# A change to a kernel

A Trainium2 kernel in raw Bass. Each change is traced through the code before it is run; then its result is given, and at the end why.

## The inputs

From the reference program:

~~~python
kernel_name = 'mk_adj_preln_d4_adj_r2_6800c9'
~~~

The reference program's inputs, by name, type and shape:

~~~text
x: float32 [64, 128, 128]
adj: float32 [64, 128, 128]
nodemask: float32 [64, 128]
L0_gnn_weight: float32 [5, 128, 128]
L0_gnn_w_ih: float32 [384, 128]
L0_gnn_w_hh: float32 [384, 128]
L0_gnn_b_ih: float32 [384]
L0_gnn_b_hh: float32 [384]
L1_gnn_theta: float32 [128, 128]
L1_gnn_W_h: float32 [128, 128]
L1_gnn_W_t: float32 [128, 128]
L1_gnn_b_t: float32 [128]
L2_gnn_W1: float32 [5, 128, 256]
L2_gnn_b1: float32 [5, 256]
L2_gnn_W2: float32 [5, 256, 128]
L2_gnn_b2: float32 [5, 128]
L2_gnn_fusion_w: float32 [5]
L3_gnn_W: float32 [128, 128]
L3_gnn_b: float32 [128]
~~~

## The kernel

This version passes the check below. Parts that the changes do not touch are left out, as marked.

~~~python
import concourse.bass as bass
from concourse import mybir
from contextlib import ExitStack
LN_EPS = 1e-5
QUAD = 4
QUADS = 4
LAYERS = 5
GROUP_RUNS = [[(0, 25)], [(0, 9)], [(0, 1), (9, 15)], [(6, 9), (12, 15)], [(3, 6), (9, 12)]]
GROUP_GRAPHS = [4, 8, 16, 16, 16]
ZONE = 25
def graph_stack(nc, x, adj, nodemask, conv_w, w_ih, w_hh, b_ih, b_hh, theta, W_h, W_t, b_t,
                W1, b1, W2, b2, fusion_w, W3, b3, out):
    f32, f32r = mybir.dt.float32, mybir.dt.float32r
    ALU, ACT, AX = mybir.AluOpType, mybir.ActivationFunctionType, mybir.AxisListType
    B, N, D = x.shape
    RG = QUAD * QUADS
    HALF = RG // 2
    ROUNDS = B // RG
    STEPS = LAYERS * QUADS
    PRODUCED = STEPS + QUADS
# ... lines 21 to 24 left out
    TILES = [(g, t * G, G, G * SIZE[g]) for g, G in enumerate(GROUP_GRAPHS) for t in range(RG // G)]
    TILES.sort(key=lambda tile: tile[1] + tile[2])
    NT = len(TILES)
    ctx = ExitStack()
    with ctx:
# ... lines 30 to 32 left out
        ident = sb("ident", [128, 128])
        neg_half, neg_one, eps_ln, eps_deg = (sb(n, [128, RG]) for n in ("neg_half", "neg_one", "eps_ln", "eps_deg"))
        top_ones = sb("top_ones", [128, 128])
        gmask = [sb(f"gmask{g}", [128, GROUP_GRAPHS[g]]) for g in range(NG)]
        mask_nat = sb("mask_nat", [B, 128])
        w3T = sb("w3T", [128, 128])
# ... lines 39 to 44 left out
        bt_bc, b3_bc = sb("bt_bc", [128, 128]), sb("b3_bc", [128, 128])
# ... lines 46 to 51 left out
        x_res = sb("x_res", [128, RG, 128])
        edge = sb("edge", [128, RG, 128])
        adjT = sb("adjT", [128, RG, 128])
        adjTI = sb("adjTI", [128, RG, 128])
# ... lines 56 to 59 left out
        norm1, dis, dis_mask = sb("norm1", [128, RG]), sb("dis", [128, RG]), sb("dis_mask", [128, RG])
# ... lines 61 to 66 left out
        xn = sb("xn", [128, RG, 128])
        hT = sb("hT", [128, RG, 128])
# ... lines 69 to 74 left out
        gr, gz, rh, pre, gn, hd, zd = ([sb(f"{n}{i}", [128, 512]) for i in range(2)]
# ... lines 76 to 83 left out
        normT = sb("normT", [128, NT, 128])
        packed = sb("packed", [128, NT, 128])
        sup1 = sb("sup1", [128, 2, E])
        hid = sb("hid", [128, 2, EH, 128])
# ... lines 88 to 94 stand in the diff
        bank += [ctx.enter_context(nc.psum_tensor(f"bank{i}", [128, 512], f32)) for i in (6, 7)]
        T_BANK, G_BANK, R_BANK, Z_BANK, H_BANK, I_BANK, A_BANK, B_BANK = bank
        sem = {n: ctx.enter_context(nc.semaphore(n)) for n in (
            "weights_loaded", "late_weights_loaded", "x_loaded", "adj_loaded", "rows_loaded", "stored",
# ... lines 99 to 114 left out
        for L in range(4):
            for n in ("stats", "mv", "var", "pow", "rstd", "xn", "turned", "h"):
                sem[f"ln{L}_{n}"] = ctx.enter_context(nc.semaphore(f"ln{L}_{n}"))
        def cols(q):
            return slice(q * QUAD, (q + 1) * QUAD)
        def per_graph(t, q):
            return t[:, cols(q)].unsqueeze(2).to_broadcast([128, QUAD, 128])
        def per_quad(t):
            return t[:].unsqueeze(1).to_broadcast([128, QUAD, 128])
        def quad(t):
            return t.rearrange("p (b d) -> p b d", b=QUAD)
        def turns(stages, units=QUADS):
            def turn_of(turn):
                for n in reversed(range(len(stages))):
                    if 0 <= turn - n < units and stages[n]:
                        stages[n](turn - n)
            return [lambda turn=turn: turn_of(turn) for turn in range(units + len(stages) - 1)]
        def pipelined(stages, units=QUADS):
            for turn in turns(stages, units):
                turn()
        def middle_layers(second_layer, turn_zone, grouped):
            begun = {ENDS: (), ENDS + 1: (0,), ENDS + 2: (1,), ENDS + 3: range(2, len(grouped))}
            for t in range(3, ENDS + QUADS):
                second_layer[t]()
                if t >= ENDS:
                    if turn_zone:
# ... lines 141 to 159 stand in the diff
                     for ra in range(len(GROUP_RUNS[g])) for ca in range(len(GROUP_RUNS[g]))]
        block = ctx.enter_context(nc.Block())
        @block.sync
        def _(sp):
# ... lines 164 to 176 left out
            def load_x(r):
                for b in range(0, RG, HALF):
                    sp.dma_start(x_in[:, b:b + HALF], x[bass.ds(r * RG + b, HALF)].rearrange("b n d -> n b d")
                                 ).then_inc(sem["x_loaded"], 16)
# ... lines 181 to 187 left out
            sp.dma_start(bih[:], b_ih.rearrange("(g c) -> c g", g=3)).then_inc(w, 16)
            sp.dma_start(bhh[:], b_hh.rearrange("(g c) -> c g", g=3)).then_inc(w, 16)
            sp.dma_start(fw[:], fusion_w.partition_broadcast(128)).then_inc(w, 16)
# ... lines 191 to 193 left out
            for i, t in enumerate((theta, W_h, W_t)):
                sp.dma_start(wl1[:, i * 128:(i + 1) * 128], t).then_inc(w, 16)
            sp.dma_start(bt_bc[:], b_t.partition_broadcast(128)).then_inc(w, 16)
            sp.dma_start(b3_bc[:], b3.partition_broadcast(128)).then_inc(w, 16)
            sp.dma_start(w1_sb[:], W1.rearrange("g d e -> d g e")).then_inc(w, 16)
            for g in range(NG):
# ... lines 200 to 227 stand in the diff
                for j in range(QUAD):
                    last = nc.tensor.transpose(dst[:, j * 128:(j + 1) * 128], adj_in[:, q * QUAD + j, :], ident[:])
# ... lines 230 to 233 left out
            def turn_first_norm(r, q):
                pe.wait_ge(sem["ln0_xn"], r * QUADS + q + 1)
# ... lines 236 to 242 stand in the diff
                pe.wait_ge(sem["adjT_ready"], r * QUADS + QUADS)
                pe.wait_ge(sem["blocks_ready"], r + 1)
                for k, (g, b0, G, n) in enumerate(TILES):
                    half, at = BLOCK_AT[k]
                    last = nc.tensor.transpose((A_BANK, B_BANK)[half][0:n, at:at + n], blocks[0:n, k, 0:n], ident[0:n, 0:n])
                last.then_inc(sem["blocks_turned"], 1)
            def turn_h(new, s):
                pe.wait_ge(sem["h_new"], new)
# ... lines 251 to 253 left out
            def aggregate(step, s):
                pe.wait_ge(sem["hn_ready"], step + 1)
                for j in range(QUAD):
                    last = nc.tensor.matmul(G_BANK[:, j * 128:(j + 1) * 128], hn[s % 2][:, j, :],
                                            edge[:, s * QUAD + j, :], start=True, stop=True)
                last.then_inc(sem["g_made"], 1)
            def split_matmul(dst, w_hi, w_lo, m_hi, m_lo, start, stop):
# ... lines 261 to 267 stand in the diff
                pe.wait_ge(sem["h_lo_new"], steps + n + 1)
                pe.wait_ge(sem["hb_ready"], steps + n + 1)
                split_matmul(H_BANK, whh_hi[:, 2, :], whh_lo[:, 2, :], h_hi[s][:], h_lo[s][:], True, True).then_inc(sem["gates_h"], 1)
                pe.wait_ge(sem["r_ready"], steps + n + 1)
# ... lines 272 to 277 stand in the diff
                ch, cl = wc_hi[:, layer, :], wc_lo[:, layer, :]
                split_matmul(R_BANK, ch[:, 0:128], cl[:, 0:128], g_hi[k][:], g_lo[k][:], False, True).then_inc(sem["gates_r"], 1)
                pe.wait_ge(sem["pre_ready"], steps + n + 1)
                split_matmul(I_BANK, ch[:, 256:384], cl[:, 256:384], g_hi[k][:], g_lo[k][:], True, True).then_inc(sem["gates_n"], 1)
# ... lines 282 to 286 left out
            pe.wait_ge(sem["h_new"], QUADS)
# ... lines 288 to 295 left out
            nc.tensor.transpose(bank[5][:, 256:256 + B], mask_nat[:], ident[0:B, 0:B]).then_inc(sem["w_turned"], 1)
            pe.wait_ge(sem["w_turned_read"], 1)
            for l in range(LAYERS):
                fold = nc.tensor.matmul(bank[(0, 1, 6, 7, 2)[l]][:, 0:384], convT[:, l, :],
# ... lines 300 to 306 stand in the diff
                    if q:
                        pe.wait_ge(sem[f"ln{L}_h"], quads + q)
                    for j in range(QUAD):
                        last = nc.tensor.transpose(dst[:, j * 128:(j + 1) * 128], xn[:, q * QUAD + j, :], ident[:])
                    last.then_inc(sem[f"ln{L}_turned"], 1)
                def turn_out(q):
                    pe.wait_ge(sem["h_new"], r * PRODUCED + STEPS + q + 1)
# ... lines 314 to 347 left out
                def l1_aggregate(q):
# ... lines 349 to 353 left out
                    for j in range(QUAD):
                        last = nc.tensor.matmul(G_BANK[:, j * 128:(j + 1) * 128], adjT[:, q * QUAD + j, :],
                                                f_hom[:, q % 2, j * 128:(j + 1) * 128], start=True, stop=True)
                    last.then_inc(sem["l1_agg"], 1)
                second_layer = turns([turn_out, None, lambda q: turn_norm(1, q, T_BANK), l1_linear, l1_aggregate,
# ... lines 359 to 375 stand in the diff
                    for j in range(QUAD):
                        b = q * QUAD + j
                        last = nc.tensor.transpose(T_BANK[:, b * ZONE:(b + 1) * ZONE], xn[0:ZONE, b, :],
                                                   ident[0:ZONE, 0:ZONE])
                    last.then_inc(sem["zone_turned"], 1)
                tiles = snap(pe, r * NT)
                def l2_support(k):
                    g, b0, G, n = TILES[k]
                    pe.wait_ge(sem["packed_ready"], tiles + k + 1)
                    nc.tensor.matmul(R_BANK[0:n, 0:E], packed[:, k, 0:n], w1_sb[:, g, :],
                                     start=True, stop=True).then_inc(sem["l2_sup1"], 1)
                def l2_hidden(k):
# ... lines 388 to 393 left out
                def l2_support2(k):
                    g, b0, G, n = TILES[k]
                    pe.wait_ge(sem["l2_hid_read"], tiles + k + 1)
# ... lines 397 to 400 left out
                def l2_conv2(k):
                    g, b0, G, n = TILES[k]
                    pe.wait_ge(sem["l2_sup2_read"], tiles + k + 1)
                    if k:
# ... lines 405 to 447 stand in the diff
                i = 0 if L == 0 else 1
                if graphs[0] == 0:
                    act.wait_ge(sem[f"ln{L}_rstd"], r * QUADS + q + 1)
                for j in graphs:
                    b = q * QUAD + j
                    last = nc.scalar.activation(dst[0:parts, j, :], src[0:parts, b, :], ACT.Relu,
                                                bias=shift[i][0:parts, b:b + 1], scale=rstd[i][0:parts, b:b + 1])
                if graphs[-1] == QUAD - 1:
# ... lines 456 to 462 stand in the diff
                                     ).then_inc(sem["adjT_ready"], 1)
            def read_blocks(r, tiles):
                if tiles[0] == 0:
# ... lines 466 to 478 left out
            def step_of(steps, n, following=True, early=(), late=()):
# ... lines 480 to 494 left out
                act.wait_ge(sem["pre_ready"], steps + n + 2)
# ... lines 496 to 498 left out
            for q in range(QUADS):
                first_h(0, q)
            act.wait_ge(sem["wc_made"], 1)
            for l in range(LAYERS):
# ... lines 503 to 509 stand in the diff
                    nc.scalar.activation(hT[:, cols(q), :], quad(T_BANK[:, :]), ACT.Copy).then_inc(sem[f"ln{L}_h"], 1)
                def l1_read_linear(q):
# ... lines 512 to 515 left out
                    nc.scalar.activation(f_hom[:, k, :], R_BANK[:], ACT.Copy).then_inc(sem["l1_f_hom"], 1)
                    act.wait_ge(sem["l1_gate_lin"], quads + q + 1)
                    nc.scalar.activation(gate_th[k][:], Z_BANK[:], ACT.Tanh, scale=0.5).then_inc(sem["l1_gate"], 1)
                def l1_exp(q):
# ... lines 520 to 525 left out
                    nc.scalar.activation(ex[k][:], quad(neg[k][:, :]), ACT.Exp, scale=-1.0).then_inc(sem["l1_exp"], 1)
                second_layer = turns([None, lambda q: norm_relu(1, r, q, x_res, xn[:, cols(q), :]),
                                      lambda q: turned_norm(1, q), l1_read_linear, None, l1_exp, None,
                                      lambda q: norm_relu(2, r, q, x_res, xn[:, cols(q), :], ZONE)])
# ... lines 530 to 543 stand in the diff
                for k in range(STEPS):
                    step_of(r * STEPS, k, k + 1 < STEPS, early[k], late[k])
                    if k >= 17:
                        second_layer[k - 17]()
                def pack_zone(q):
# ... lines 549 to 560 left out
                tiles = snap(act, r * NT)
                def read_support(k):
                    n = TILES[k][3]
                    act.wait_ge(sem["l2_sup1"], tiles + k + 1)
                    nc.scalar.activation(sup1[0:n, k % 2, :], R_BANK[0:n, 0:E], ACT.Copy).then_inc(sem["l2_sup1_read"], 1)
                def read_hidden(k):
                    g, b0, G, n = TILES[k]
                    act.wait_ge(sem["l2_hid"], tiles + k + 1)
                    for e in range(EH):
                        last = nc.scalar.activation(hid[:, k % 2, e, 0:n], Z_BANK[:, e * 128:e * 128 + n], ACT.Relu,
# ... lines 571 to 590 stand in the diff
            nc.gpsimd.memset(neg_one[:], -1.0)
            nc.gpsimd.memset(eps_ln[:], LN_EPS)
# ... lines 593 to 595 left out
            nc.gpsimd.memset(ident[:], 0.0).then_inc(sem["cleared"], 1)
# ... lines 597 to 602 left out
            pool.sem_inc(sem["stored"], 16)
            for n in ("hb_ready", "r_ready", "z_ready", "pre_ready"):
                pool.sem_inc(sem[n], 1)
            def power(L, r, q):
                c, i = cols(q), 0 if L == 0 else 1
                pool.wait_ge(sem[f"ln{L}_mv"], r * QUADS + q + 1)
                nc.gpsimd.tensor_tensor(var_eps[i][:, c], mv[i][:, c, 1], eps_ln[:, c], ALU.add)
                nc.gpsimd.tensor_tensor(neg_mean[i][:, c], mv[i][:, c, 0], neg_one[:, c], ALU.mult).then_inc(sem[f"ln{L}_var"], 1)
                pool.wait_ge(sem[f"ln{L}_var"], r * QUADS + q + 1)
                nc.gpsimd.tensor_tensor(rstd[i][:, c], var_eps[i][:, c], neg_half[:, c], ALU.pow).then_inc(sem[f"ln{L}_pow"], 1)
                pool.wait_ge(sem[f"ln{L}_pow"], r * QUADS + q + 1)
                nc.gpsimd.tensor_tensor(shift[i][:, c], neg_mean[i][:, c], rstd[i][:, c], ALU.mult).then_inc(sem[f"ln{L}_rstd"], 1)
            def group_power(r):
                pool.wait_ge(sem["group_safe"], r + 1)
                nc.gpsimd.tensor_tensor(deg_pow[:], deg_safe[:], neg_half[:, 0:NT], ALU.pow).then_inc(sem["group_pow"], 1)
            def low_half(new, s):
                pool.wait_ge(sem["h_hi_new"], new + 1)
                nc.gpsimd.tensor_tensor(h_lo[s][:], h[s][:], h_hi[s][:].bitcast(f32), ALU.subtract).then_inc(sem["h_lo_new"], 1)
            for q in range(QUADS):
# ... lines 622 to 628 stand in the diff
                def add_identity(q):
                    pool.wait_ge(sem["adjT_ready"], quads + q + 1)
                    nc.gpsimd.tensor_tensor(adjTI[:, cols(q), :], adjT[:, cols(q), :],
                                            per_quad(ident), ALU.add).then_inc(sem["adjTI_made"], 1)
                def second_layer_degrees():
                    pool.wait_ge(sem["degs"], r * QUADS + QUADS)
                    nc.gpsimd.tensor_tensor(degs1[:], deg1[:], eps_deg[:], ALU.add)
                    nc.gpsimd.tensor_scalar(degs3[:], deg3[:], 1.0, 1e-8, ALU.add, ALU.add).then_inc(sem["degs_eps"], 1)
                    pool.wait_ge(sem["degs_eps"], r + 1)
                    nc.gpsimd.tensor_tensor(norm1[:], degs1[:], neg_half[:], ALU.pow).then_inc(sem["norm1_ready"], 1)
                def last_layer_degrees():
                    nc.gpsimd.tensor_tensor(dis[:], degs3[:], neg_half[:], ALU.pow).then_inc(sem["dis_ready"], 1)
                    pool.wait_ge(sem["dis_ready"], r + 1)
                    nc.gpsimd.tensor_tensor(dis_mask[:], dis[:], mask_r[:], ALU.mult).then_inc(sem["norms"], 1)
                def scale_adjT(q):
                    pool.wait_ge(sem["norm1_ready"], r + 1)
                    nc.gpsimd.tensor_tensor(adjT[:, cols(q), :], adjT[:, cols(q), :], per_graph(norm1, q),
                                            ALU.mult).then_inc(sem["adjT_scaled"], 1)
                def scale_adjTI(q):
                    pool.wait_ge(sem["adjTI_made"], quads + q + 1)
                    nc.gpsimd.tensor_tensor(adjTI[:, cols(q), :], adjTI[:, cols(q), :], per_graph(dis, q),
                                            ALU.mult).then_inc(sem["adjTI_scaled"], 1)
                def clear_fused():
                    nc.gpsimd.memset(fused[:], 0.0).then_inc(sem["fused_zero"], 1)
                second_layer = turns([lambda q: power(1, r, q), None, None, None, None, None,
# ... lines 654 to 669 stand in the diff
                    if k < STEPS - QUADS:
                        low_half(r * STEPS + (QUADS + k), k % QUADS)
                    for piece in beside[k]:
# ... lines 673 to 686 stand in the diff
                i = 0 if L == 0 else 1
# ... lines 688 to 690 left out
            def mean_variance(L, r, q, parts=128):
                i = 0 if L == 0 else 1
                dve.wait_ge(sem[f"ln{L}_stats"], r * QUADS + q + 1)
                pause(dve, "dve_passed")
                for j in range(QUAD):
                    last = nc.vector.bn_aggr(mv[i][0:parts, q * QUAD + j, :], stats[i][0:parts, q * QUAD + j, :])
                last.then_inc(sem[f"ln{L}_mv"], 1)
            def norm_stats(L, r, q, src, parts=128):
                graph_stats(L, q, src, parts)
                mean_variance(L, r, q, parts)
            def edges(r, q):
                if q == 0:
                    dve.wait_ge(sem["adj_loaded"], r * 32 + 32)
                nc.vector.tensor_scalar(edge[:, cols(q), :], adj_in[:, cols(q), :], 0.0, None,
                                        ALU.not_equal).then_inc(sem["edge_ready"], 1)
            def degrees_abs(q):
                nc.vector.tensor_reduce(out=deg1[:, cols(q)], in_=adj_in[:, cols(q), :], op=ALU.add, axis=AX.X,
                                        apply_absolute_value=True)
            def degrees(r, q):
                nc.vector.tensor_reduce(out=deg3[:, cols(q)], in_=adj_in[:, cols(q), :], op=ALU.add, axis=AX.X
                                        ).then_inc(sem["degs"], 1)
                if q == QUADS - 1:
                    dve.wait_ge(sem["degs"], r * QUADS + QUADS)
                    dve.sem_inc(sem["adj_in_free"], 1)
# ... lines 715 to 724 left out
            def group_norms(r):
                dve.wait_ge(sem["group_pow"], r + 1)
                nc.vector.tensor_tensor(dinv[:], deg_pow[:], deg_some[:], ALU.mult).then_inc(sem["group_sum"], 1)
                dve.wait_ge(sem["group_sum"], 3 * r + 3)
# ... lines 729 to 745 left out
            def split_h(new, s):
                dve.wait_ge(sem["h_new"], new + 1)
                nc.vector.tensor_copy(h_hi[s][:], h[s][:]).then_inc(sem["h_hi_new"], 1)
# ... lines 749 to 752 left out
            def step_of(steps, new, n, following=True, beside=()):
# ... lines 754 to 772 left out
                nc.vector.scalar_tensor_tensor(h[s][:], zd[k][:], 0.5, gn[k][:], ALU.mult, ALU.add).then_inc(sem["h_new"], 1)
# ... lines 774 to 809 left out
            dve.wait_ge(sem["dve_setup"], 2)
# ... lines 811 to 817 stand in the diff
                        dve.wait_ge(sem["x_loaded"], r * 32 + 64)
                    graph_stats(0, q, x_in)
                def l1_residual(q):
# ... lines 821 to 831 left out
                    norm_stats(1, r, q, x_res)
                def l1_gate(q):
                    k = q % 2
# ... lines 835 to 841 stand in the diff
                                            ).then_inc(sem["l1_agg_n"], 1)
# ... lines 843 to 853 left out
                def l1_finish(q):
                    k = q % 2
                    dve.wait_ge(sem["l1_exp"], quads + q + 1)
                    nc.vector.scalar_tensor_tensor(gated[k][:], mix[k][:], 0.0, ex[k][:, :, :].rearrange("p b d -> p (b d)"),
                                                   ALU.max, ALU.add).then_inc(sem["l1_elu"], 1)
                    dve.wait_ge(sem["l1_elu"], quads + q + 1)
                    nc.vector.scalar_tensor_tensor(x_res[:, cols(q), :], quad(gated[k][:, :]), -1.0, x_res[:, cols(q), :],
                                                   ALU.add, ALU.add).then_inc(sem["l1_out"], 1)
# ... lines 862 to 879 stand in the diff
                    for piece in after[k]:
                        piece()
                tiles = snap(dve, r * NT)
                def read_support2(k):
                    n = TILES[k][3]
                    dve.wait_ge(sem["l2_sup2"], tiles + k + 1)
                    nc.vector.tensor_copy(sup2[0:n, k % 2, :], H_BANK[0:n, 0:128]).then_inc(sem["l2_sup2_read"], 1)
                def add_group(k):
                    g, b0, G, n = TILES[k]
                    dve.wait_ge(sem["l2_conv2"], tiles + k + 1)
                    nc.vector.tensor_scalar(conv2[:, k % 2, 0:n], I_BANK[:, 0:n], b2_sb[:, g:g + 1], 0.0,
                                            ALU.add, ALU.max).then_inc(sem["l2_conv2_read"], 1)
                    dve.wait_ge(sem["l2_conv2_read"], tiles + k + 1)
                    if k:
                        dve.wait_ge(sem["l2_added"], tiles + k)
# ... lines 895 to 897 left out
                    for a, b in GROUP_RUNS[g]:
                        dst = fused[:, a:b, b0:b0 + G]
                        last = nc.vector.scalar_tensor_tensor(
                            dst, conv2[:, k % 2, m0 * G:(m0 + b - a) * G].rearrange("d (n b) -> d n b", b=G),
                            fshare[:, g:g + 1], dst, ALU.mult, ALU.add)
# ... lines 903 to 930 stand in the diff
def kernel(**inputs):
# ... lines 932 to 945 left out
~~~

## The check

Each version is built for the chip and then run in the instruction-level simulator with its race detector on. The run must end, and the outputs must be finite and agree with the reference within bounds. A version can fail by a data race, a semaphore race, a deadlock, NaN or inf, wrong values, a read of memory that it has not written, or a refusal by the build. The simulator fills memory that was never written with NaN and refuses most reads of bytes that still belong to an earlier tile.

## Change 1, to the kernel above

~~~diff
--- before.py
+++ after.py
@@ -88,7 +88,8 @@
         sup2 = sb("sup2", [128, 2, 128])
         conv2 = sb("conv2", [128, 2, 128])
         fused = sb("fused", [128, ZONE, RG])
-        y, scaled = zd, hd
+        y = [hT[:, q * QUAD:(q + 1) * QUAD, :] for q in range(QUADS)]
+        scaled = [packed[:, 4 * i:4 * i + QUAD, :] for i in range(2)]
         bank = [ctx.enter_context(nc.psum_tensor(f"bank{i}", [128, 512], f32)) for i in range(2)]
         quad_bank = ctx.enter_context(nc.psum_tensor("quad_bank", [128, 4, 512], f32))
         bank += [quad_bank[:, i, :] for i in range(4)]
@@ -141,19 +142,26 @@
                         turn_zone(t - ENDS)
                     for u in begun[t]:
                         grouped[u]()
+        def both(first, second):
+            def work():
+                first()
+                second()
+            return work
         def pause(engine, passed):
             engine.sem_inc(sem[passed], 1)
         def snap(engine, value):
             return value if isinstance(value, int) else engine.snap(value)
         def every_round(engine, work):
-            with engine.Fori(0, ROUNDS - 1) as r:
-                work(r, True)
-            work(ROUNDS - 1, False)
+            work(0, False, True)
+            with engine.Fori(1, ROUNDS - 1) as r:
+                work(r, True, True)
+            work(ROUNDS - 1, True, False)
         BLOCK_AT, used = [], [0, 0]
         for _, _, _, n in TILES:
             half = 0 if used[0] + n <= 512 else 1
             BLOCK_AT.append((half, used[half]))
             used[half] += n
+        LAST_LAYER_STEPS = 11
         ENDS = 7
         N_EARLY, N_LATE = 8, 13
         row_loads = [(g, t, ra, ca) for g in range(NG) for t in range(RG // GROUP_GRAPHS[g])
@@ -200,28 +208,35 @@
                 sp.dma_start(w2_sb[:, g], W2[g].rearrange("(k e) d -> e k d", k=EH)).then_inc(w, 16)
             sp.dma_start(b2_sb[:], b2.rearrange("g d -> d g")).then_inc(w, 16)
             sp.dma_start(b1_sb[:], b1.rearrange("g (k e) -> e g k", k=EH)).then_inc(w, 16)
-            def round_of_transfers(r, following):
+            def store_round(done):
+                for q in range(QUADS):
+                    sp.wait_ge(sem["out_ready"], done * QUADS + (q + 1 - QUADS))
+                    sp.dma_start(out[bass.ds(done * RG + (q * QUAD - RG), QUAD)].rearrange("b n d -> n b d"),
+                                 x_res[:, cols(q), :]).then_inc(sem["stored"], 16)
+            def round_of_transfers(r, before, following):
+                if following:
+                    sp.wait_ge(sem["ln0_xn"], r * QUADS + QUADS)
+                    load_x(r + 1)
+                if before:
+                    store_round(r)
                 sp.wait_ge(sem["stored"], r * (16 * QUADS) + 16)
                 for b in range(0, RG, HALF):
                     sp.dma_start(x_res[:, b:b + HALF], x[bass.ds(r * RG + b, HALF)].rearrange("b n d -> n b d")
                                  ).then_inc(sem["x_res_loaded"], 16)
                 if following:
-                    sp.wait_ge(sem["ln0_xn"], r * QUADS + QUADS)
-                    load_x(r + 1)
                     sp.wait_ge(sem["adj_in_free"], 2 * r + 2)
                     load_adjacency(r + 1)
                     sp.wait_ge(sem["rows_free"], r + 1)
                     load_rows(r + 1)
-                for q in range(QUADS):
-                    sp.wait_ge(sem["out_ready"], r * QUADS + q + 1)
-                    sp.dma_start(out[bass.ds(r * RG + q * QUAD, QUAD)].rearrange("b n d -> n b d"),
-                                 x_res[:, cols(q), :]).then_inc(sem["stored"], 16)
             every_round(sp, round_of_transfers)
+            store_round(ROUNDS)
             sp.wait_ge(sem["stored"], 16 + 16 * QUADS * ROUNDS)
         @block.tensor
         def _(pe):
-            def turn_adjacency(r, q):
+            def turn_adjacency(r, q, before):
                 dst = (A_BANK, B_BANK)[q % 2]
+                if before and q < 2:
+                    pe.wait_ge(sem["l3_y" if q == 0 else "l3_scaled"], r * QUADS)
                 pe.wait_ge(sem["adj_loaded"], r * 32 + 32)
                 if q >= 2:
                     pe.wait_ge(sem["adjT_ready"], r * QUADS + q - 1)
@@ -236,7 +251,7 @@
                 if q >= 2:
                     pe.wait_ge(sem["h_new"], r * PRODUCED + q - 1)
                 for j in range(QUAD):
-                    last = nc.tensor.transpose((H_BANK, I_BANK)[q % 2][:, j * 128:(j + 1) * 128],
+                    last = nc.tensor.transpose((A_BANK, B_BANK)[q % 2][:, j * 128:(j + 1) * 128],
                                                xn0[:, q * QUAD + j, :], ident[:])
                 last.then_inc(sem["ln0_turned"], 1)
             def turn_blocks(r):
@@ -261,7 +276,7 @@
                 nc.tensor.matmul(dst[:], w_hi, m_hi, start=start, stop=False)
                 nc.tensor.matmul(dst[:], w_lo, m_hi, start=False, stop=False)
                 return nc.tensor.matmul(dst[:], w_hi, m_lo, start=False, stop=stop)
-            def step_of(steps, new, n, following=True):
+            def step_of(steps, new, n, following=True, middle=None):
                 s, layer, k = n % QUADS, n // QUADS, n % 2
                 if following:
                     turn_h(new + n + 2, (n + 1) % QUADS)
@@ -272,6 +287,8 @@
                 split_matmul(R_BANK, whh_hi[:, 0, :], whh_lo[:, 0, :], h_hi[s][:], h_lo[s][:], True, False)
                 pe.wait_ge(sem["z_ready"], steps + n + 1)
                 split_matmul(Z_BANK, whh_hi[:, 1, :], whh_lo[:, 1, :], h_hi[s][:], h_lo[s][:], True, False)
+                if middle:
+                    middle()
                 pe.wait_ge(sem["g_lo_ready"], steps + n + 1)
                 if following:
                     aggregate(steps + n + 1, (n + 1) % QUADS)
@@ -300,7 +317,55 @@
                                         wihT[:, :, :].rearrange("e g c -> e (g c)"), start=True, stop=True)
             fold.then_inc(sem["wc_made"], 1)
             pe.wait_ge(sem["setup_done"], 1)
-            def round_of_products(r, following):
+            def last_layer(done):
+                middle, after = [None] * STEPS, [None] * STEPS
+                def number(q):
+                    return done * QUADS + (q + 1 - QUADS)
+                def back(q):
+                    if q == 0:
+                        pe.wait_ge(sem["l2_added"], done * NT)
+                    else:
+                        pe.wait_ge(sem["l2_out"], number(q - 1))
+                    for j in range(QUAD):
+                        last = nc.tensor.transpose(A_BANK[0:ZONE, j * 128:(j + 1) * 128], fused[:, :, q * QUAD + j], ident[:])
+                    last.then_inc(sem["l2_back"], 1)
+                def turn(q):
+                    pe.wait_ge(sem["ln3_xn"], number(q))
+                    if q:
+                        pe.wait_ge(sem["ln3_h"], number(q - 1))
+                    for j in range(QUAD):
+                        last = nc.tensor.transpose(B_BANK[:, j * 128:(j + 1) * 128], xn[:, q * QUAD + j, :], ident[:])
+                    last.then_inc(sem["ln3_turned"], 1)
+                def linear(q):
+                    pe.wait_ge(sem["ln3_h"], number(q))
+                    if q:
+                        pe.wait_ge(sem["l3_y"], number(q - 1))
+                    else:
+                        pe.wait_ge(sem["l2_out"], number(QUADS - 1))
+                    for j in range(QUAD):
+                        nc.tensor.matmul(A_BANK[:, j * 128:(j + 1) * 128], hT[:, q * QUAD + j, :], w3T[:],
+                                         start=True, stop=False)
+                        last = nc.tensor.matmul(A_BANK[:, j * 128:(j + 1) * 128], top_ones[:], b3_bc[:],
+                                                start=False, stop=True)
+                    last.then_inc(sem["l3_lin"], 1)
+                def aggregate_last(q):
+                    pe.wait_ge(sem["l3_y"], number(q))
+                    if q:
+                        pe.wait_ge(sem["l3_scaled"], number(q - 1))
+                    else:
+                        pe.wait_ge(sem["adjTI_scaled"], number(QUADS - 1))
+                        pe.wait_ge(sem["ln3_h"], number(QUADS - 1))
+                    for j in range(QUAD):
+                        last = nc.tensor.matmul(B_BANK[:, j * 128:(j + 1) * 128], adjTI[:, q * QUAD + j, :], y[q][:, j, :],
+                                                start=True, stop=True)
+                    last.then_inc(sem["l3_agg"], 1)
+                for q in range(QUADS):
+                    after[q] = lambda q=q: back(q)
+                    middle[3 + q] = lambda q=q: turn(q)
+                    after[4 + q] = lambda q=q: linear(q)
+                    middle[7 + q] = lambda q=q: aggregate_last(q)
+                return middle, after
+            def round_of_products(r, before, following):
                 quads = snap(pe, r * QUADS)
                 def turn_norm(L, q, dst):
                     pe.wait_ge(sem[f"ln{L}_xn"], quads + q + 1)
@@ -359,17 +424,19 @@
                                       None, None, None])
                 pe.wait_ge(sem["h_new"], r * PRODUCED + QUADS)
                 pe.wait_ge(sem["edge_ready"], quads + QUADS)
+                if before:
+                    pe.wait_ge(sem["l2_conv2_read"], r * NT)
                 turn_h(r * PRODUCED + 1, 0)
                 aggregate(r * STEPS, 0)
-                beside = [None] * STEPS
+                middle, after = last_layer(r) if before else ([None] * STEPS, [None] * STEPS)
                 for q in range(QUADS):
-                    beside[1 + q] = lambda q=q: turn_adjacency(r, q)
-                beside[15] = lambda: turn_blocks(r)
-                beside[17:] = second_layer[0:3]
+                    after[10 + q] = lambda q=q: turn_adjacency(r, q, before)
+                after[15] = lambda: turn_blocks(r)
+                after[17:] = second_layer[0:3]
                 for k in range(STEPS):
-                    step_of(r * STEPS, r * PRODUCED, k, following=k + 1 < STEPS)
-                    if beside[k]:
-                        beside[k]()
+                    step_of(r * STEPS, r * PRODUCED, k, k + 1 < STEPS, middle[k])
+                    if after[k]:
+                        after[k]()
                 def turn_zone(q):
                     pe.wait_ge(sem["ln2_xn"], quads + q + 1)
                     pause(pe, "pe_passed")
@@ -405,43 +472,17 @@
                         pe.wait_ge(sem["l2_conv2_read"], tiles + k)
                     nc.tensor.matmul(I_BANK[:, 0:n], sup2[0:n, k % 2, :], normT[0:n, k, 0:n],
                                      start=True, stop=True).then_inc(sem["l2_conv2"], 1)
-                middle_layers(second_layer, turn_zone, turns([l2_support, l2_hidden, l2_support2, l2_conv2], NT))
-                pe.wait_ge(sem["l2_added"], tiles + NT)
-                def l3_back(q):
-                    if q >= 2:
-                        pe.wait_ge(sem["l2_out"], quads + q - 1)
-                    for j in range(QUAD):
-                        last = nc.tensor.transpose((A_BANK, B_BANK)[q % 2][0:ZONE, j * 128:(j + 1) * 128],
-                                                   fused[:, :, q * QUAD + j], ident[:])
-                    last.then_inc(sem["l2_back"], 1)
-                def l3_linear(q):
-                    pe.wait_ge(sem["ln3_h"], quads + q + 1)
-                    if q:
-                        pe.wait_ge(sem["l3_y"], quads + q)
-                    for j in range(QUAD):
-                        nc.tensor.matmul(G_BANK[:, j * 128:(j + 1) * 128], hT[:, q * QUAD + j, :], w3T[:],
-                                         start=True, stop=False)
-                        last = nc.tensor.matmul(G_BANK[:, j * 128:(j + 1) * 128], top_ones[:], b3_bc[:],
-                                                start=False, stop=True)
-                    last.then_inc(sem["l3_lin"], 1)
-                def l3_aggregate(q):
-                    pe.wait_ge(sem["l3_y"], quads + q + 1)
-                    if q == 0:
-                        pe.wait_ge(sem["l2_out"], quads + QUADS)
-                        pe.wait_ge(sem["adjTI_scaled"], quads + QUADS)
-                    if q >= 2:
-                        pe.wait_ge(sem["out_ready"], quads + q - 1)
-                    for j in range(QUAD):
-                        last = nc.tensor.matmul((A_BANK, B_BANK)[q % 2][:, j * 128:(j + 1) * 128],
-                                                adjTI[:, q * QUAD + j, :], y[q % 2][:, j * 128:(j + 1) * 128],
-                                                start=True, stop=True)
-                    last.then_inc(sem["l3_agg"], 1)
-                def turn_norms(q):
-                    turn_norm(3, q, T_BANK)
-                    if following:
-                        turn_first_norm(r + 1, q)
-                pipelined([l3_back, None, turn_norms, l3_linear, l3_aggregate])
+                grouped = turns([l2_support, l2_hidden, l2_support2, l2_conv2], NT)
+                if following:
+                    for q in range(QUADS):
+                        grouped[4 + q] = both(grouped[4 + q], lambda q=q: turn_first_norm(r + 1, q))
+                middle_layers(second_layer, turn_zone, grouped)
             every_round(pe, round_of_products)
+            middle, after = last_layer(ROUNDS)
+            for k in range(LAST_LAYER_STEPS):
+                for piece in (middle[k], after[k]):
+                    if piece:
+                        piece()
         @block.scalar
         def _(act):
             def norm_relu(L, r, q, src, dst, parts=128, graphs=range(QUAD)):
@@ -456,7 +497,7 @@
                     last.then_inc(sem[f"ln{L}_xn"], 1)
             def first_h(r, q):
                 act.wait_ge(sem["ln0_turned"], r * QUADS + q + 1)
-                nc.scalar.activation(h[q][:], (H_BANK, I_BANK)[q % 2][:], ACT.Copy).then_inc(sem["h_new"], 1)
+                nc.scalar.activation(h[q][:], (A_BANK, B_BANK)[q % 2][:], ACT.Copy).then_inc(sem["h_new"], 1)
             def read_adjacency(r, q):
                 act.wait_ge(sem["adj_turned"], r * QUADS + q + 1)
                 nc.scalar.activation(adjT[:, cols(q), :], quad((A_BANK, B_BANK)[q % 2][:, :]), ACT.Copy
@@ -503,7 +544,24 @@
                 nc.scalar.activation(wc_hi[:, l, :], bank[(0, 1, 6, 7, 2)[l]][:, 0:384], ACT.Copy).then_inc(sem["wc_hi_made"], 1)
             act.wait_ge(sem["dve_setup"], 1)
             nc.scalar.activation(fexp[:], fw[:], ACT.Exp, bias=fmax[:]).then_inc(sem["fexp_done"], 1)
-            def round_of_activations(r, following):
+            def last_layer(done):
+                early, late = [()] * STEPS, [()] * STEPS
+                def normalise(q, graphs):
+                    norm_relu(3, done - 1, q, x_res, xn[:, cols(q), :], graphs=graphs)
+                def read_norm(q):
+                    act.wait_ge(sem["ln3_turned"], done * QUADS + (q + 1 - QUADS))
+                    nc.scalar.activation(hT[:, cols(q), :], quad(B_BANK[:, :]), ACT.Copy).then_inc(sem["ln3_h"], 1)
+                def read_linear(q):
+                    act.wait_ge(sem["l3_lin"], done * QUADS + (q + 1 - QUADS))
+                    nc.scalar.activation(y[q], quad(A_BANK[:, :]), ACT.Copy).then_inc(sem["l3_y"], 1)
+                for q in range(QUADS):
+                    early[2 + q] += (lambda q=q: normalise(q, range(0, 2)),)
+                    late[3 + q] = (lambda q=q: read_norm(q),)
+                    early[5 + q] += (lambda q=q: read_linear(q),)
+                for q in range(QUADS):
+                    late[2 + q] += (lambda q=q: normalise(q, range(2, 4)),)
+                return early, late
+            def round_of_activations(r, before, following):
                 quads = snap(act, r * QUADS)
                 def turned_norm(L, q):
                     act.wait_ge(sem[f"ln{L}_turned"], quads + q + 1)
@@ -530,14 +588,14 @@
                 turned_h(r * STEPS, 0)
                 aggregate_hi(r * STEPS, 0)
                 turned_h(r * STEPS + 1, 1)
-                early, late = [()] * STEPS, [()] * STEPS
+                early, late = last_layer(r) if before else ([()] * STEPS, [()] * STEPS)
                 for q in range(QUADS):
-                    early[2 + q] = (lambda q=q: read_adjacency(r, q),)
+                    early[11 + q] += (lambda q=q: read_adjacency(r, q),)
                 if following:
                     for b in range(RG):
                         def norm_graph(q=b // QUAD, j=b % QUAD):
                             norm_relu(0, r + 1, q, x_in, xn0[:, cols(q), :], graphs=[j])
-                        (late if b % 2 else early)[6 + b // 2] = (norm_graph,)
+                        (late if b % 2 else early)[7 + b // 2] += (norm_graph,)
                 for i in range(3):
                     part = range(NT * i // 3, NT * (i + 1) // 3)
                     (late if i % 2 else early)[16 + i // 2] = (lambda part=part: read_blocks(r, part),)
@@ -571,20 +629,16 @@
                                                     bias=b1_sb[:, g, e:e + 1])
                     last.then_inc(sem["l2_hid_read"], 1)
                 act.wait_ge(sem["late_weights_loaded"], 16 * N_LATE)
-                middle_layers(second_layer, pack_zone, turns([read_support, read_hidden, None, None], NT))
-                def normalise(q):
-                    norm_relu(3, r, q, x_res, xn[:, cols(q), :])
-                def read_norms(q):
-                    turned_norm(3, q)
-                    if following:
-                        first_h(r + 1, q)
-                def l3_read_linear(q):
-                    act.wait_ge(sem["l3_lin"], quads + q + 1)
-                    if q >= 2:
-                        act.wait_ge(sem["l3_agg"], quads + q - 1)
-                    nc.scalar.activation(y[q % 2][:], G_BANK[:], ACT.Copy).then_inc(sem["l3_y"], 1)
-                pipelined([None, normalise, read_norms, l3_read_linear])
+                grouped = turns([read_support, read_hidden, None, None], NT)
+                if following:
+                    for q in range(QUADS):
+                        grouped[5 + q] = both(grouped[5 + q], lambda q=q: first_h(r + 1, q))
+                middle_layers(second_layer, pack_zone, grouped)
             every_round(act, round_of_activations)
+            early, late = last_layer(ROUNDS)
+            for k in range(LAST_LAYER_STEPS):
+                for piece in early[k] + late[k]:
+                    piece()
         @block.gpsimd
         def _(pool):
             nc.gpsimd.memset(neg_half[:], -0.5)
@@ -622,7 +676,7 @@
                 power(0, 0, q)
             for q in range(QUADS):
                 low_half(q, q)
-            def round_of_small_work(r, following):
+            def round_of_small_work(r, before, following):
                 quads = snap(pool, r * QUADS)
                 def mask_of_round():
                     nc.gpsimd.tensor_copy(mask_r[:], mask_all[:, bass.ds(r * RG, RG)]).then_inc(sem["mask_round"], 1)
@@ -654,16 +708,16 @@
                                       lambda q: power(2, r, q)])
                 beside = [()] * STEPS
                 for q in range(QUADS):
+                    if before:
+                        beside[q] = (lambda q=q: power(3, r - 1, q),)
                     if following:
-                        beside[q] = (lambda q=q: power(0, r + 1, q),)
-                    beside[4 + q] = (lambda q=q: add_identity(q),)
-                beside[8] = (mask_of_round, lambda: group_power(r), second_layer_degrees)
-                beside[9] = (last_layer_degrees,)
-                beside[10] = (lambda: scale_adjT(0),)
-                beside[11] = tuple(lambda q=q: scale_adjT(q) for q in (1, 2, 3))
-                beside[12] = tuple(lambda q=q: scale_adjTI(q) for q in (0, 1))
-                beside[13] = tuple(lambda q=q: scale_adjTI(q) for q in (2, 3))
-                beside[14] = (clear_fused,)
+                        beside[4 + q] = (lambda q=q: power(0, r + 1, q),)
+                    beside[11 + q] = (lambda q=q: add_identity(q), lambda q=q: scale_adjT(q))
+                beside[8] = (mask_of_round, lambda: group_power(r))
+                beside[9] = (second_layer_degrees,)
+                if before:
+                    beside[10] = (lambda: pool.wait_ge(sem["out_ready"], r * QUADS),)
+                beside[15] = (clear_fused,)
                 for k in range(3):
                     beside[17 + k] = (second_layer[k],)
                 for k in range(STEPS):
@@ -673,14 +727,15 @@
                         piece()
                 for turn in second_layer[3:]:
                     turn()
+                last_layer_degrees()
                 if following:
-                    pipelined([lambda q: power(3, r, q), None, None,
-                               lambda q: low_half(r * STEPS + (STEPS + q), q)])
-                    pool.wait_ge(sem["out_ready"], quads + QUADS)
-                else:
                     for q in range(QUADS):
-                        power(3, r, q)
+                        low_half(r * STEPS + (STEPS + q), q)
+                for q in range(QUADS):
+                    scale_adjTI(q)
             every_round(pool, round_of_small_work)
+            for q in range(QUADS):
+                power(3, ROUNDS - 1, q)
         @block.vector
         def _(dve):
             def graph_stats(L, q, src, parts=128):
@@ -811,7 +866,28 @@
             nc.vector.reciprocal(finv[:], fsum[:]).then_inc(sem["dve_setup"], 1)
             dve.wait_ge(sem["dve_setup"], 3)
             nc.vector.tensor_scalar(fshare[:], fexp[:], finv[:], None, ALU.mult)
-            def round_of_elementwise(r, following):
+            def last_layer(done):
+                after = [()] * STEPS
+                def grouped_residual(q):
+                    dve.wait_ge(sem["l2_back"], done * QUADS + (q + 1 - QUADS))
+                    nc.vector.tensor_tensor(x_res[0:ZONE, cols(q), :], quad(A_BANK[:, :])[0:ZONE],
+                                            x_res[0:ZONE, cols(q), :], ALU.add).then_inc(sem["l2_out"], 1)
+                    dve.wait_ge(sem["l2_out"], done * QUADS + (q + 1 - QUADS))
+                    norm_stats(3, done - 1, q, x_res)
+                def finish(q):
+                    dve.wait_ge(sem["l3_agg"], done * QUADS + (q + 1 - QUADS))
+                    if q == 0:
+                        dve.wait_ge(sem["norms"], done)
+                    nc.vector.tensor_tensor(scaled[q % 2], quad(B_BANK[:, :]), per_graph(dis_mask, q),
+                                            ALU.mult).then_inc(sem["l3_scaled"], 1)
+                    dve.wait_ge(sem["l3_scaled"], done * QUADS + (q + 1 - QUADS))
+                    nc.vector.scalar_tensor_tensor(x_res[:, cols(q), :], scaled[q % 2], 0.0, x_res[:, cols(q), :],
+                                                   ALU.max, ALU.add).then_inc(sem["out_ready"], 1)
+                for q in range(QUADS):
+                    after[q] = (lambda q=q: grouped_residual(q),)
+                    after[7 + q] = (lambda q=q: finish(q),)
+                return after
+            def round_of_elementwise(r, before, following):
                 quads = snap(dve, r * QUADS)
                 def next_stats(q):
                     if q == 0:
@@ -835,7 +911,6 @@
                     het = (H_BANK, I_BANK)[k]
                     if q == 0:
                         dve.wait_ge(sem["norm1_ready"], r + 1)
-                        dve.wait_ge(sem["norms"], r + 1)
                     dve.wait_ge(sem["l1_gate"], quads + q + 1)
                     dve.wait_ge(sem["l1_agg"], quads + q + 1)
                     nc.vector.tensor_tensor(quad(agg_n[k][:, :]), quad(G_BANK[:, :]), per_graph(norm1, q), ALU.mult
@@ -862,18 +937,20 @@
                     dve.wait_ge(sem["l1_out"], quads + q + 1)
                     norm_stats(2, r, q, x_res, ZONE)
                 second_layer = turns([l1_residual, None, None, None, l1_gate, None, l1_finish, None])
-                gap, after = [()] * STEPS, [()] * STEPS
+                gap, after = [()] * STEPS, last_layer(r) if before else [()] * STEPS
                 for q in range(QUADS):
+                    if not before:
+                        gap[q], after[q] = (lambda q=q: degrees_abs(q),), (lambda q=q: degrees(r, q),)
                     if following:
-                        gap[q], after[q] = (lambda q=q: next_stats(q),), (lambda q=q: mean_variance(0, r + 1, q),)
-                    gap[4 + q], after[4 + q] = (lambda q=q: degrees_abs(q),), (lambda q=q: degrees(r, q),)
+                        gap[4 + q] = (lambda q=q: next_stats(q),)
+                        after[4 + q] += (lambda q=q: mean_variance(0, r + 1, q),)
                 gap[8] = (lambda: group_degrees(r),)
-                after[9] = (lambda: group_norms(r),)
+                after[9] += (lambda: group_norms(r),)
                 for half in range(2):
                     gap[10 + half] = (lambda half=half: group_blocks(r, half),)
                     gap[12 + half] = (lambda half=half: group_identity(r, half),)
                 for k in range(3):
-                    after[17 + k] = (second_layer[k],)
+                    after[17 + k] += (second_layer[k],)
                 aggregate_lo(r * STEPS, 0)
                 for k in range(STEPS):
                     step_of(r * STEPS, r * PRODUCED, k, k + 1 < STEPS, gap[k])
@@ -903,28 +980,18 @@
                         m0 += b - a
                     last.then_inc(sem["l2_added"], 1)
                 dve.wait_ge(sem["late_weights_loaded"], 16 * N_LATE)
-                middle_layers(second_layer, None, turns([None, None, read_support2, add_group], NT))
-                def l2_residual(q):
-                    dve.wait_ge(sem["l2_back"], quads + q + 1)
-                    nc.vector.tensor_tensor(x_res[0:ZONE, cols(q), :], quad((A_BANK, B_BANK)[q % 2][:, :])[0:ZONE],
-                                            x_res[0:ZONE, cols(q), :], ALU.add).then_inc(sem["l2_out"], 1)
-                    dve.wait_ge(sem["l2_out"], quads + q + 1)
-                    norm_stats(3, r, q, x_res)
-                    if following:
-                        edges(r + 1, q)
-                def l3_split(q):
-                    if following:
-                        split_h(r * PRODUCED + (PRODUCED + q), q)
-                def l3_finish(q):
-                    k = q % 2
-                    dve.wait_ge(sem["l3_agg"], quads + q + 1)
-                    nc.vector.tensor_tensor(quad(scaled[k][:, :]), quad((A_BANK, B_BANK)[k][:, :]), per_graph(dis_mask, q),
-                                            ALU.mult).then_inc(sem["l3_scaled"], 1)
-                    dve.wait_ge(sem["l3_scaled"], quads + q + 1)
-                    nc.vector.scalar_tensor_tensor(x_res[:, cols(q), :], quad(scaled[k][:, :]), 0.0, x_res[:, cols(q), :],
-                                                   ALU.max, ALU.add).then_inc(sem["out_ready"], 1)
-                pipelined([l2_residual, None, None, l3_split, l3_finish])
+                grouped = turns([None, None, read_support2, add_group], NT)
+                if following:
+                    for q in range(QUADS):
+                        grouped[2 + q] = both(grouped[2 + q], lambda q=q: edges(r + 1, q))
+                        grouped[2 + 2 * q] = both(grouped[2 + 2 * q], lambda q=q: degrees_abs(q))
+                        grouped[3 + 2 * q] = both(grouped[3 + 2 * q], lambda q=q: degrees(r + 1, q))
+                        grouped[6 + q] = both(grouped[6 + q], lambda q=q: split_h(r * PRODUCED + (PRODUCED + q), q))
+                middle_layers(second_layer, None, grouped)
             every_round(dve, round_of_elementwise)
+            for pieces in last_layer(ROUNDS):
+                for piece in pieces:
+                    piece()
 _INS = ['x', 'adj', 'nodemask', 'L0_gnn_weight', 'L0_gnn_w_ih', 'L0_gnn_w_hh', 'L0_gnn_b_ih', 'L0_gnn_b_hh',
         'L1_gnn_theta', 'L1_gnn_W_h', 'L1_gnn_W_t', 'L1_gnn_b_t', 'L2_gnn_W1', 'L2_gnn_b1', 'L2_gnn_W2',
         'L2_gnn_b2', 'L2_gnn_fusion_w', 'L3_gnn_W', 'L3_gnn_b']
~~~

### Trace

1. Hunks in order.
   - Buffers: `y` becomes four views of `hT`, and `scaled` two views of `packed`.
   - Helpers: `both` is added. `every_round` peels round 0 and passes `before`.
   - SP: `store_round(done)` stores the previous round, and `load_x` moves first.
   - PE: `turn_first_norm` uses A_BANK/B_BANK. `step_of` gains `middle`. `last_layer` uses A_BANK/B_BANK. Adjacency turns move to `after[10+q]`, and first-norm turns go into `grouped[4+q]`.
   - ACT: `first_h` reads A/B. `last_layer` fills early/late, and `read_adjacency` moves to `early[11+q]`.
   - Pool: `power(3, r-1)`, an `out_ready` wait at 10, identity and scale at 11 to 14, and `last_layer_degrees` at the end.
   - DVE: `last_layer` in `after`, next stats at 4 to 7, next edges and degrees in `grouped`, and the `norms` wait moved.

2. Shapes. RG = 16, so NT = 4+2+1+1+1 = 9. `packed[:, 4:8, :]` fits in 9 tiles, and `hT[:, 12:16, :]` fits in 16. Each view is [128, 4, 128], matching `quad(bank)`. `y[q][:, j, :]` is a plain 128-column operand. No allocation is added.

3. Does `y` destroy an `hT` still to be read? `read_linear(q)` waits `l3_lin` number q+1, and `linear(q)` is the reader of that quad. `linear(q+1)` reads another quad. Round r rewrites `hT` in `turned_norm(1, ...)` at step 19, after `ln1_turned`, which PE increments later than `l3_agg`. The Trainium skill (TensorE) states that matmuls start and complete in program order. Closed.

4. Is `scaled` safe in `packed`? PE's last `packed` read leads through `l2_conv2`, `l2_added` and `l2_back` to the DVE finish. The next `pack_zone` follows `ln1_rstd`, itself later than the DVE finish. `finish(q)` waits on its own `l3_scaled` before rereading. Closed.

5. A_BANK through a middle round.
   - PE starts after `h_new >= r*PRODUCED+QUADS`, so all four `first_h` reads are over.
   - `back(0)` waits `l2_added >= r*9`, and `back(q)` waits `l2_out` of q-1.
   - `linear(0)` waits `l2_out` of 3, and `linear(q)` waits `l3_y` of q-1.
   - `turn_adjacency(0)` waits `l3_y >= r*QUADS`.
   
   Every reader is waited for.

6. B_BANK. `turn(q)` waits `ln3_h` of q-1. `aggregate_last(0)` waits `ln3_h` of 3, and later ones wait `l3_scaled` of q-1. `turn_adjacency(1)` waits `l3_scaled >= r*QUADS`. First-norm turns in `grouped[4..7]` follow ACT's `read_blocks`, which precede the `ln1_xn` that PE has waited on. No bank conflict. `middle` runs while the R and Z groups are open, but writes only A/B, so no zero region of those groups is cleared.

7. Does PE overwrite R, Z, H or I at the next round's start? The removed `l2_added` wait at round end is replaced by `pe.wait_ge(sem["l2_conv2_read"], r * NT)`. That read closes I_BANK, and its chain closes H, Z and R. Closed.

8. Adjacency counts. `load_adjacency(r+1)` waits `adj_in_free >= 2r+2`, with one increment visible in `degrees`. Round 0 runs degrees(0) at steps 0 to 3. The load then permits degrees(1) in the middle layers, which gives the share for round 1. Degrees for r+1 cannot come before their load, because `edges(r+1, 0)` waits `adj_loaded`. The other increment stands in left-out lines.

9. Can degrees(r+1) overwrite `deg1`/`deg3` before Pool reads them? `l1_gate(0)` waits `norm1_ready >= r+1`, and that follows both Pool additions through `degs_eps`. `grouped[2]` runs at t=10, after that gate. Indices reach 9 of 12 entries: `degrees_abs` at 2, 4, 6, 8 and `degrees` at 3, 5, 7, 9. Closed.

10. Removed `norms` wait. `dis_mask` is now read only in `finish`, which waits `norms >= done`. Its next overwrite is at Pool's round end, after Pool's `out_ready >= r*QUADS`. That wait also guards `clear_fused` at 15 and `add_identity` at 11 against last-layer reads. `scale_adjT(q)` writes what `add_identity(q)` has just read, on the same partitions. The skill's GPSIMD page lets one core start N+1 only after its share of N, so on the chip the reads come first.

11. SP. In round r, `ln0_xn >= 4r+4` is already met from round r-1. `load_x` frees the stats at steps 4 to 7, then the stores follow `out_ready`. `stored >= 64r+16` counts Pool's 16 plus 64 per round, a full count, so `x_res` is reloaded only after its stores land. `l1_residual` begins at step 17. No cycle.

12. Step-wise waits for the last layer. `grouped_residual(q)` at DVE `after[q]` needs PE `after[q]`. `power(3)` is at Pool q, ACT normalises at 2+q, PE turns at `middle[3+q]`, and ACT `read_norm` is at `late[3+q]`. PE `linear(q)` at `after[4+q]` needs `l3_y` of q-1 from ACT `early[4+q]`, the same index. Could ACT reach that only after PE step 5+q has begun? The position of `early` in ACT's `step_of` is left out; printed lines show no such dependence. `aggregate_last` at `middle[7+q]` needs `early[5+q]` and DVE `after[6+q]`, both earlier.

13. List building on ACT. `late[3+q] =` is assigned before `late[2+q] +=`, so `late[3]` holds `read_norm(0)` and then the second half of normalise(1). Norm graphs occupy 7 to 14 with `+=`. The `ln3_xn` increment comes only with graph 3, once per quad. Nothing is lost.

14. Tail with done=ROUNDS. ACT pieces end at index 8 and PE pieces at 10, inside 11. At k=5 PE runs turn(2), which needs `late[4]`, and then linear(1), which needs `early[5]`. ACT's `early[5]` needs linear(0) at PE 4. Pool's four `power` calls stand after its loop. DVE runs four residuals and then four finishes. `store_round(ROUNDS)` precedes the last `stored` wait. It terminates.

15. Middle-layer order. PE `grouped[6]` turns first-norm quad 2 after `h_new` from ACT `grouped[5]`. That ACT turn needs only PE turns up to 5. DVE `split_h(q)` at `grouped[6+q]` needs ACT `grouped[5+q]`. Pool's `low_half` calls follow. `turn_out(3)` read the old `h` earlier on PE, and ACT waits `ln0_turned`. Closed.

16. Statistics set 1 is shared by layer 3 of r-1 and layer 1 of r. ACT's reads of `rstd` end before `l3_agg`. `power(1)` runs at 17, after Pool's `out_ready` wait. Closed.

17. No fault is established. The riskiest new access is A_BANK/B_BANK passing from the last layer to adjacency turns, closed by `pe.wait_ge(sem["l3_y" if q == 0 else "l3_scaled"], r * QUADS)`. The remaining doubt is the left-out place of `early`, where a cycle would show as a hang. The forecast is a pass.

Verdict before the run: it passes the check (chance of passing: 77 in 100).

### Result

The version passed the check.

## Why change 1 passed

A near version deadlocked:

~~~text
DeadlockException: Deadlock detected!
simulate(): machine quiescent with 19 timeline(s) still parked — deadlock:
  core 0 I-1158: parked on SemWait { wait: SyncWait { sync_type: semaphore, id: 169, ant_name: Some("l1_diff"), wait_mode: sem_ge_imm, wait_value: Some(1), wait_reg: None }, receive_overhead_ns: 12 }
  core 0 I-4208: parked on SemWait { wait: SyncWait { sync_type: semaphore, id: 171, ant_name: Some("l1_mix"), wait_mode: sem_ge_imm, wait_value: Some(1), wait_reg: None }, receive_overhead_ns: 8 }
[cut]
~~~

From that version to this one:

~~~diff
--- before.py
+++ after.py
@@ -912,5 +912,4 @@
                     if q == 0:
                         dve.wait_ge(sem["norm1_ready"], r + 1)
-                        dve.wait_ge(sem["norms"], r + 1)
                     dve.wait_ge(sem["l1_gate"], quads + q + 1)
                     dve.wait_ge(sem["l1_agg"], quads + q + 1)
~~~

The rule comes from the code: each engine runs its queue in order, so a wait must not stand before work that its own producer waits for.

The change moves `last_layer_degrees()`, which makes `norms`, from Pool's `beside[9]` to after `for turn in second_layer[3:]`. That loop holds `power(2, r, q)`, which waits on `ln2_mv`. DVE raises `ln2_mv` in `norm_stats(2, r, q, x_res, ZONE)`, after `l1_out`, whose increment stands in `l1_finish`; `l1_gate(0)` comes earlier on the same queue.

The near version kept `dve.wait_ge(sem["norms"], r + 1)` in `l1_gate`. In round 0 DVE then waited for a value that Pool would raise only after DVE had passed that wait. The message shows waits on `l1_diff` and `l1_mix` for 1. Those come, likely, downstream of the stalled gate; their producers are left out, and the printed part does not name the `norms` wait. The one-line difference pins it.

Dropping the wait loses no data order. `l1_gate` reads `norm1`, still covered by `dve.wait_ge(sem["norm1_ready"], r + 1)`. `dis_mask` is read in `finish`, under `dve.wait_ge(sem["norms"], done)`, a round later or in the tail. In the starting kernel the wait was harmless because `beside[9]` ran before the second layer.

On a chip. No chip run of this version is shown, and a pass in the simulator leaves that open.

The trace in hindsight. The forecast was right. Step 10 decided the removed wait, but only on the data side: `dis_mask` is read in `finish`, under its own `norms` wait. It did not ask what keeping the wait would do, so the cycle through `power(2, r, q)` and `ln2_mv` was missed, and step 17 ranked the A_BANK/B_BANK hand-over as the riskiest. The recount (NT = 9, 12 grouped turns, 64r+16, indices 7 to 14) agrees. Step 12 rested on the left-out position of `early` in ACT's `step_of`, and step 8 on a left-out `adj_in_free` increment; the pass settles both for the simulator.

To carry over. When a producer is moved later in one engine's queue, check each wait on its semaphore: if the producer's new place follows work that needs the waiting engine to go on past that wait, the two engines lock unless the wait is dropped or moves behind that work, as here to the real reader.
